# A change to a kernel

A Trainium2 kernel in raw Bass. Each change is traced through the code before it is run; then its result is given, and at the end why.

## The inputs

The reference program's inputs, by name, type and shape:

~~~text
x: float32 [16, 112, 256]
ctx_1024: float32 [16, 375, 256]
L0_attn_wq: float32 [256, 64]
L0_attn_bq: float32 [64]
L0_attn_wk: float32 [256, 64]
L0_attn_bk: float32 [64]
L0_attn_wv: float32 [256, 64]
L0_attn_bv: float32 [64]
L0_attn_wo: float32 [64, 256]
L0_attn_bo: float32 [256]
L0_xattn_Wqkv: float32 [256, 768]
L0_xattn_bqkv: float32 [768]
L0_xattn_Wqkv_aux: float32 [256, 768]
L0_xattn_bqkv_aux: float32 [768]
L0_xattn_Wo: float32 [256, 256]
L0_xattn_bo: float32 [256]
L0_xattn_g: float32 [16]
L0_ffn_W_exp: float32 [256, 1024]
L0_ffn_b_exp: float32 [1024]
L0_ffn_up_weights: float32 [10, 512, 2, 2]
L0_ffn_up_bias: float32 [1024]
L0_ffn_down_weights: float32 [10, 512, 2, 2]
L0_ffn_W_con: float32 [1024, 256]
L0_ffn_b_con: float32 [256]
L0_ffn_down_bias: float32 [256]
L1_attn_qkv_w: float32 [768, 256]
L1_attn_out_w: float32 [256, 256]
L1_xattn_W_q: float32 [256, 256]
L1_xattn_W_kv: float32 [256, 512]
L1_ffn_w_gate: float32 [704, 256]
L1_ffn_w_up: float32 [704, 256]
L1_ffn_w_down: float32 [256, 704]
~~~

## The kernel

This version passes the check below. Parts that the changes do not touch are left out, as marked.

~~~python
from contextlib import ExitStack
import concourse.bass as bass
from concourse import mybir
F32 = mybir.dt.float32
BF16 = mybir.dt.bfloat16
I32 = mybir.dt.int32
ACT = mybir.ActivationFunctionType
ALU = mybir.AluOpType
AX = mybir.AxisListType
B, T, D = 16, 112, 256
TC, KT = 375, 125
NK = TC // KT
KD = D // 128
G = 4
NG = B // G
H, HD = 16, 16
# ... lines 17 to 20 left out
BLK = 16
# ... lines 22 to 31 left out
NORMS = {"f": NG, "r": NG + B, "c": 2 * NG + B, "m": 2 * NG + 2 * B}
class Sems:
    def __init__(self, nc, ctx):
        self.nc, self.ctx, self.made = nc, ctx, {}
# ... lines 36 to 43 left out
def build(nc, a, c, out):
    with ExitStack() as ctx:
        def sb(name, shape, dt=F32):
            return ctx.enter_context(nc.sbuf_tensor(name, shape, dt))
        def ps(name, shape, dt=F32):
            return ctx.enter_context(nc.psum_tensor(name, shape, dt))
        s = Sems(nc, ctx)
        PS = ps("PS", [128, 4, 512])
        PT = ps("PT", [128, 2, 512])
        PO = ps("PO", [128, 2, 512])
        X = sb("X", [T, B, D])
        ident = sb("ident", [128, 128])
# ... lines 56 to 60 left out
        headsum = sb("headsum", [128, 128])
# ... lines 62 to 98 left out
        c_wq = sb("c_wq", [128, KD, D])
        c_wk = sb("c_wk", [128, KD, D])
        c_wv = sb("c_wv", [128, KD, D])
# ... lines 102 to 115 left out
        xn = sb("xn", [T, G, D])
        xnT = sb("xnT", [128, KD, G * T])
# ... lines 118 to 120 left out
        eps_rms = sb("eps_rms", [128, 1])
        qT = sb("qT", [128, KD, 4 * T])
        kT = sb("kT", [128, KD, T + TC])
        vv = sb("vv", [KT, NK + 1, H, HD + 1])
        qm = sb("qm", [128, H, T])
        ctxT = [sb("ctxT%d" % i, [128, KD, TC]) for i in range(2)]
# ... lines 127 to 141 left out
        rms = big[:, 2 * NK * 8 * T:2 * NK * 8 * T + KD * (T + TC)].rearrange("p (k t) -> p k t", k=KD)
        def ln_vector(v, n, src, w, nb, dst=None):
            ln_measure(v, n, src, w, nb)
            ln_apply(v, n, src, w, nb, dst)
        def ln_measure(v, n, src, w, nb=1):
# ... lines 147 to 154 left out
        def ln_apply(v, n, src, w, nb=1, dst=None):
# ... lines 156 to 160 left out
        def ln_scalar(act, n, w, nb):
            act.wait_ge(s("ln_meanvar"), w + NORMS[n])
            act.activation(logvar[:, 0:nb], meanvar[:, 0:nb, 1], ACT.Ln,
                           bias=eps_ln[0:T, :]).then_inc(s("ln_logvar"), 1)
            act.wait_ge(s("ln_logvar"), w + NORMS[n])
            act.activation(rstd[:, 0:nb], logvar[:, 0:nb], ACT.Exp,
                           scale=-0.5).then_inc(s("ln_rstd"), 1)
# ... lines 168 to 174 left out
        def take_wait(gp, at=0):
            gp.tensor_tensor(tick_g[:, at:at + 1], tick_g[:, 3:4], tick_g[:, 4:5], ALU.add)
        def ours(g):
            return 0 <= g < NG
        def p1_vector(v):
# ... lines 180 to 258 left out
            v.memset(PO[:, 0, :], 0.0).then_inc(s("x_tables"), 1)
# ... lines 260 to 268 left out
        def p1_scalar(act):
            def norm_in(g):
                act.wait_ge(s("n_measured"), 2 * g + 2)
                act.activation(n_logvar[:], n_meanvar[:, :, 1], ACT.Ln, bias=eps_ln[0:T, :]).then_inc(s("n_scale"), 1)
                act.wait_ge(s("n_scale"), 2 * g + 1)
                act.activation(n_rstd[:], n_logvar[:], ACT.Exp, scale=-0.5).then_inc(s("n_scale"), 1)
            def norm_out(g):
                act.wait_ge(s("ln_meanvar"), g + 1)
                act.activation(logvar[:], meanvar[:, :, 1], ACT.Ln, bias=eps_ln[0:T, :]).then_inc(s("ln_logvar"), 1)
                act.wait_ge(s("ln_logvar"), g + 1)
                act.activation(rstd[:], logvar[:], ACT.Exp, scale=-0.5).then_inc(s("ln_rstd"), 1)
            def apply_out(g):
                act.wait_ge(s("ln_less"), g + 1)
                for j in range(G):
                    last = act.activation(xnallg[:, g, j, :], Xg[:, g, j, :], ACT.Identity, scale=rstd[:, j:j + 1],
                                          bias=y_less[:, j:j + 1])
                last.then_inc(s("ln_xn"), 1)
            def turned_in(g):
                act.wait_ge(s("n_tr"), g + 1)
                act.activation(xnT[:], PS[:, 0:KD, 0:G * T], ACT.Copy).then_inc(s("n_xnT"), 1)
            norm_in(0)
            act.wait_ge(s("ld_qkv"), 16 * 5)
            act.activation(a_bqs[:], a_bqk[:, 0:1], ACT.Copy, scale=HS ** -0.5).then_inc(s("gate"), 1)
# ... lines 292 to 294 left out
            for g in range(NG + 1):
                if g < 2:
                    norm_in(g + 2)
                if g == NG - 1:
                    act.wait_ge(s("ld_w"), 16 * NW)
                    for i, sign in enumerate((1.0, -1.0)):
                        act.activation(x_gate[:, i, :], x_g[:], ACT.Exp, scale=sign).then_inc(s("gate"), 1)
                if ours(g):
                    act.wait_ge(s("a_qkv"), g + 1)
                    act.activation(qT[0:HS, 0, 0:G * T], PS[0:HS, 2, 0:G * T], ACT.Identity, scale=HS ** -0.5,
                                   bias=a_bqs[:]).then_inc(s("a_q"), 1)
                if ours(g - 1):
                    act.wait_ge(s("a_ptr"), g)
                    act.activation(p1pT, PT[0:T, 1, 0:G * T], ACT.Copy).then_inc(s("a_pT"), 1)
                if ours(g - 2):
                    norm_out(g - 2)
                if ours(g - 1):
                    act.wait_ge(s("a_z"), g)
                    act.activation(p1z, PO[0:HS, 1, 0:G * T], ACT.Copy).then_inc(s("a_zT"), 1)
# ... lines 314 to 324 left out
        def p1_tensor(pe):
            def inputs(g):
                pe.wait_ge(s("n_xn"), g + 1)
                for k in range(KD):
                    for j in range(G):
                        last = pe.transpose(PS[:, k, j * T:(j + 1) * T], xnallg[:, g, j, k * 128:(k + 1) * 128], ident[0:T, 0:T])
                last.then_inc(s("n_tr"), 1)
# ... lines 332 to 351 left out
            def scores(g):
                pe.wait_ge(s("a_q"), g + 1)
                pe.wait_ge(s("a_k"), g + 1)
                pe.matmul(PT[0:T, 0, 0:G * T].rearrange("p (j n) -> p j n", j=G), identb[:], bcast(causalb[:], 1, G),
                          start=True, stop=False, skip_group_check=True)
                for j in range(G):
                    last = pe.matmul(PT[0:T, 0, j * T:(j + 1) * T], qT[0:HS, 0, j * T:(j + 1) * T],
                                     kT[0:HS, 0, j * T:(j + 1) * T], start=False, stop=j == G - 1, skip_group_check=True)
                last.then_inc(s("a_scores"), 1)
# ... lines 361 to 394 left out
        def ctx_load(sp, read, each):
            for i in range(2):
                if read == "c_vp":
                    sp.wait_ge(s("x_vp"), (B - 1 + i) * 3)
                sp.dma_start(ctxT[i][:], a["ctx_1024"][i]).then_inc(s("ctx%d" % i), 16)
            with sp.Fori(0, (B - 2) // 2, 1) as q:
                for i in range(2):
# ... lines 402 to 408 stand in the diff
                body(c * 2 + 3, 0, True, True, True)
            body(B, 1, False, True, True)
            body(B + 1, 0, False, False, True)
        NU = 8
        NB2 = NK + 1
        ke = [big[:, i * KD * 2 * (T + TC):(i + 1) * KD * 2 * (T + TC)].rearrange("p (m e k) -> p m e k", m=KD, e=2) for i in range(2)]
# ... lines 415 to 429 left out
        def rounds2(engine, body, after_first=None):
# ... lines 431 to 441 left out
        def p2_tensor(pe):
            def unit(r, par, i):
# ... lines 444 to 457 left out
                if has(r):
                    for g in minor:
                        rows = slice(32 * g, 32 * g + 32)
                        last = pe.matmul(PS[0:T, g, 0:T + TC], q[rows, m, e, :], k[rows, m, e, :], start=True, stop=True)
                if has(r - 1):
                    for t in range(NB2):
                        n = KT if t < NK else T
                        lo = T + t * KT if t < NK else 0
                        for g in major:
                            rows = slice(32 * g, 32 * g + 32)
# ... lines 468 to 471 left out
            def weighted(b, par, m, e):
# ... lines 473 to 478 left out
                for t in range(NB2):
                    n = KT if t < NK else T
                    at = (2 * e + (1 if t < NK else 0)) * T
# ... lines 482 to 485 left out
            def queries(b, m):
                for k in range(KD):
                    pe.matmul(PH[:, 0:T], x_w[:, k, m * 128:(m + 1) * 128], xnT[:, k, 0:T], start=k == 0, stop=k == KD - 1)
                for k in range(KD):
                    last = pe.matmul(PH[:, T:2 * T], x_w[:, k, D + m * 128:D + (m + 1) * 128], xnT[:, k, 0:T],
                                     start=k == 0, stop=k == KD - 1)
                last.then_inc(s("x_qk"), 1)
            def keys(b, par, m):
                for k in range(KD):
                    last = pe.matmul((F1, F0)[m][:, 0:TC], x_wa[:, k, m * 128:(m + 1) * 128], ctxT[par][:, k, :],
                                     start=k == 0, stop=k == KD - 1)
                last.then_inc(s("x_ka"), 1)
# ... lines 498 to 513 left out
            def body(r, par):
# ... lines 515 to 595 left out
        def p2_scalar(act, norm_out, apply_out):
# ... lines 597 to 608 left out
            def queries_keys(b, par, m):
                act.wait_ge(s("x_qk"), b * 2 + (m + 1))
                for e in range(2):
                    last = act.activation(qe[par][:, m, e, :], PH[:, 0:T], ACT.Identity,
                                          scale=pmask[:, 2 + e:3 + e], bias=x_qb[:, m, e:e + 1])
                last.then_inc(s("x_q"), 1)
                for e in range(2):
                    last = act.activation(ke[par][:, m, e, 0:T], PH[:, T:2 * T], ACT.Identity,
                                          scale=pmask[:, e:e + 1], bias=x_kb[:, 0, m, e:e + 1])
                last.then_inc(s("x_k"), 1)
            def context_keys(b, par, m):
                act.wait_ge(s("x_ka"), b * 2 + (m + 1))
                for e in range(2):
                    act.activation(ke[par][:, m, e, T:T + TC], (F1, F0)[m][:, 0:TC], ACT.Identity,
                                   scale=pmask[:, e:e + 1], bias=x_kb[:, 1, m, e:e + 1]).then_inc(s("x_k"), 1)
            def body(r, par):
                exponentials(r, 0)
                if has(r - 2):
                    sums_out(r - 2, 1)
                if has(r):
                    queries_keys(r, par, 1)
                exponentials(r, 1)
                if has(r):
                    context_keys(r, par, 1)
                exponentials(r, 2)
                if has(r - 3):
                    ln_scalar(act, "f", r - 2, 1)
                    ln_shift(act, "f", r - 2)
                exponentials(r, 3)
                if has(r - 3):
                    act.activation(xnall[0:T, r - 3, :], X[:, r - 3, :], ACT.Identity, scale=rstd[:, 0:1],
                                   bias=ln_less[:, 1:2]).then_inc(s("ln_xn"), 1)
                exponentials(r, 4)
                if has(r - 1):
                    sums_out(r - 1, 0)
                exponentials(r, 5)
                exponentials(r, 6)
                if has(r + 1):
                    queries_keys(r + 1, 1 - par, 0)
                exponentials(r, 7)
                if has(r + 1):
                    context_keys(r + 1, 1 - par, 0)
# ... lines 651 to 662 left out
            act.activation(xnall[0:T, B - 1, :], X[:, B - 1, :], ACT.Identity, scale=rstd[:, 0:1],
                           bias=ln_less[:, 1:2]).then_inc(s("ln_xn"), 1)
        def p2_vector(v, norm_out):
# ... lines 666 to 679 left out
            def outputs(b, m):
                at = b * 8 + 4 * m
                bank = (F0, F1)[m][0:T, :].rearrange("p (e w r x) -> p e w r x", e=2, w=2, r=4)
# ... lines 683 to 690 left out
            def body(r, par):
                vals = vals2[par]
# ... lines 693 to 754 left out
        def p2_gpsimd(gp, fold):
            def rows(b):
                if b % G == 0:
                    gp.wait_ge(s("ln_xn"), b // G + 1)
                gp.tensor_copy(xn[:, b % 2, :], xnall[0:T, b, :]).then_inc(s("x_xs"), 1)
# ... lines 760 to 776 left out
        def p3_tensor(pe):
            pe.wait_ge(s("f_ready"), 1)
            def inputs(g):
                pe.wait_ge(s("f_xs"), g + 1)
                for k in range(KD):
                    for j in range(G):
                        last = pe.transpose(PT[:, k, j * T:(j + 1) * T], xn[:, j, k * 128:(k + 1) * 128],
                                            ident[0:T, 0:T])
                last.then_inc(s("f_tr"), 1)
# ... lines 786 to 815 left out
        def p3_scalar(act):
# ... lines 817 to 819 left out
            def hidden(g):
                act.preload_act_table(ACT.Gelu)
                for t in range(NHT):
                    act.wait_ge(s("f_hp"), g * NHT + (t + 1))
                    act.activation(hT[:, t, :], PS[:, t % 4, 0:G * T], ACT.Gelu,
                                   bias=f_hb[:, t:t + 1]).then_inc(s("f_h"), 1)
# ... lines 826 to 829 left out
            for g in range(4):
                rows = slice(32 * g, 32 * g + 32)
# ... lines 832 to 837 left out
        def p3_vector(v):
            def quantize_weights(c):
                src = m_raw[:, c, :].rearrange("p (n e) -> p n e", e=BLK)
# ... lines 841 to 852 left out
            def turned(g):
                v.wait_ge(s("f_tr"), g + 2)
                v.tensor_copy(xnT[:], PT[:, :, 0:G * T]).then_inc(s("f_xnT"), 1)
# ... lines 856 to 870 left out
        def p3_gpsimd(gp):
            gp.wait_ge(s("x_xtr"), B)
            gp.sem_inc(s("f_tr"), 1)
            with gp.Fori(0, NG, 1) as g:
                w = g + 1
                gp.wait_ge(s("ln_xn"), g * G + (G + NORMS["f"]))
                gp.wait_ge(s("f_tr"), w)
                take_wait(gp)
                gp.tensor_copy(xn[:], xnallg[:, g, :, :]).then_inc(s("f_xs"), 1)
                gp.tensor_tensor(Xg[:, g, :, :], Xg[:, g, :, :], bcast(f_bo[:], 1, G), ALU.add).then_inc(s("f_xb"), 1)
        at = 0
# ... lines 882 to 889 left out
        IN4, TURN4, SUM4, MIX4 = PT[:, 0, :], PT[:, 1, :], PO[:, 0, :], PO[:, 1, :]
        def rounds4(engine, body, behind_first):
            for r in range(-2, 4):
                body(r, r % 2)
                if r == 0:
                    behind_first()
            with engine.Fori(0, (B - 6) // 2, 1) as c:
                body(c * 2 + 4, 0)
# ... lines 898 to 903 stand in the diff
                    cols = slice(32 * i, min(32 * i + 32, T))
                    for g in range(4):
                        rows = slice(32 * g, 32 * g + 32)
                        pe.matmul(PS[0:T, g, 0:4 * T].rearrange("p (j n) -> p j n", j=4)[:, :, cols], mask4[rows, 0 if turn else 1, i, :],
                                  bcast(eye4[rows, 0:cols.stop - cols.start], 1, 4), start=i == 0, stop=False, skip_group_check=True)
                for m in range(KD):
                    for e in range(2):
                        j = 2 * m + e
                        for g in range(4):
                            rows = slice(32 * g, 32 * g + 32)
# ... lines 914 to 924 left out
            def turned():
                for j in range(4):
                    last = pe.transpose(TURN4[0:T, j * 128:(j + 1) * 128], oT4[:, j * T:(j + 1) * T], ident[:])
                last.then_inc(s("r_tr"), 1)
            def body(r, par):
                if isinstance(r, int) and r in (-2, -1):
                    contract(r + 2)
# ... lines 932 to 937 stand in the diff
                    at_least(pe, "r_oev", r - 1)
                    if not has(r):
                        pe.wait_ge(s("r_kt_out"), B)
                    turned()
                if has(r + 1):
                    at_least(pe, "r_xnT", r + 2)
# ... lines 944 to 952 left out
                if isinstance(r, int) and r == 0:
                    contract(3)
                if has(r - 1):
                    at_least(pe, "r_x", r - 2)
                    if isinstance(r, int) and r == 1:
# ... lines 958 to 963 stand in the diff
                        last = pe.matmul(MIX4[0:T, 0:D], xnT[:, k, 0:T], r_w[:, k, 2 * D:3 * D], start=k == 0, stop=k == KD - 1)
                    last.then_inc(s("r_vp"), 1)
                if has(r):
                    at_least(pe, "r_max", r + 1)
                    for j in range(4):
                        last = pe.transpose(IN4[:, j * T:(j + 1) * T], nm2[:, j // 2, j % 2, :, :].rearrange("p r x -> p (r x)"),
                                            ident[0:T, 0:T])
                    last.then_inc(s("r_nt"), 1)
                if has(r - 2):
                    at_least(pe, "r_o", (r - 2) * 2 + 2)
                    at_least(pe, "r_vals", r + 2 if has(r + 1) else B)
                    for k in range(KD):
# ... lines 976 to 981 stand in the diff
                        at_least(pe, "r_vals", r + 2)
                    for k in range(KD):
                        last = pe.transpose(MIX4[:, (KD + k) * T:(KD + k + 1) * T], xn[:, 0, k * 128:(k + 1) * 128], ident[0:T, 0:T])
                    last.then_inc(s("r_xtr"), 1)
                if isinstance(r, int) and r == -1:
                    contract(2)
                if has(r + 1):
                    at_least(pe, "r_rope", (r + 1) * 2 + 2)
                    at_least(pe, "r_o", (r - 2) * 2 + 2)
                    for j in range(4):
                        last = pe.transpose(TURN4[:, j * T:(j + 1) * T], turned4[:, j * 128:(j + 1) * 128], ident[0:T, 0:T])
                    last.then_inc(s("r_kt"), 1)
                if has(r - 2):
                    at_least(pe, "r_oTc", r - 1)
                    at_least(pe, "r_oev", r if has(r - 1) else B)
# ... lines 997 to 1006 stand in the diff
                    act.wait_ge(s("r_st"), r)
# ... lines 1008 to 1013 stand in the diff
                if has(r + 1):
                    act.wait_ge(s("r_vp"), r + 2)
                    act.activation(vals4[1 - par][0:T, NK, :, 0:HD], MIX4[0:T, 0:D].rearrange("p (h e) -> p h e", h=H),
                                   ACT.Copy).then_inc(s("r_vals"), 1)
                if has(r + 2):
                    act.wait_ge(s("r_xtr"), r + 3)
# ... lines 1020 to 1025 stand in the diff
                if has(r + 1):
                    act.wait_ge(s("r_kt"), r + 2)
                    for e in range(2):
                        act.activation(q4[1 - par][:, :, e, :], TURN4[:, 0:2 * T].rearrange("p (m t) -> p m t", m=KD), ACT.Copy,
                                       scale=pmask[:, 2 + e:3 + e])
                        last = act.activation(k4[1 - par][:, :, e, :], TURN4[:, 2 * T:4 * T].rearrange("p (m t) -> p m t", m=KD),
                                              ACT.Identity, scale=pmask[:, e:e + 1], bias=pmask[:, 4 + e:5 + e])
# ... lines 1033 to 1038 stand in the diff
                bank = TURN4[0:T, :].rearrange("p (m e g x) -> p m e g x", m=KD, e=2, g=4)
                rd = rden[:, 0, :].rearrange("p (m e g) -> p m e g", m=KD, e=2)
                v.reciprocal(rden[:, 0, :], TURN4[0:T, :].rearrange("p (h x) -> p h x", h=H)[:, :, HD]).then_inc(s("r_o"), 1)
                v.wait_ge(s("r_o"), b * 2 + 1)
                for m in range(KD):
                    last = v.tensor_tensor(o_main[:, 8 * m:8 * m + 8, :].rearrange("p (g e) d -> p e g d", e=2), bank[:, m, :, :, 0:HD],
# ... lines 1045 to 1050 stand in the diff
                    add(2)
                if has(r - 2):
                    outputs(r - 2)
                if has(r + 1):
                    v.wait_ge(s("r_qk"), r + 2)
                    pairs = IN4[0:T, 0:2 * D].rearrange("p (h i w) -> p h i w", i=HD // 2, w=2)
                    sines = rope[:, 1, :].rearrange("p (i w) -> p i w", w=2)
                    swapped = rot[:, 1, :].rearrange("p (h i w) -> p h i w", i=HD // 2, w=2)
                    v.tensor_tensor(rot[:, 0, :].rearrange("p (h d) -> p h d", d=HD), IN4[0:T, 0:2 * D].rearrange("p (h d) -> p h d", d=HD),
                                    bcast(rope[:, 0, :], 1, 2 * H), ALU.mult)
                    for w in range(2):
                        last = v.tensor_tensor(swapped[:, :, :, w], pairs[:, :, :, 1 - w], bcast(sines[:, :, w], 1, 2 * H), ALU.mult)
                    last.then_inc(s("r_rope"), 1)
                    v.wait_ge(s("r_rope"), (r + 1) * 2 + 1)
                    v.tensor_tensor(turned4, rot[:, 0, :], rot[:, 1, :], ALU.add).then_inc(s("r_rope"), 1)
                if has(r):
                    v.wait_ge(s("r_s"), r + 1)
                    for e in range(2):
                        last = v.tensor_reduce(nm2[:, :, e, :, 16 * (1 - e)].rearrange("p m r -> p r m"),
                                               PS[0:T, :, 0:4 * T].rearrange("p r (m e k) -> p r m e k", m=KD, e=2)[:, :, :, e, :],
                                               AX.X, ALU.max, negate=True)
                    last.then_inc(s("r_max"), 1)
                if isinstance(r, int) and r == 0:
                    add(3)
                if has(r - 3):
                    ln_apply(v, "c", lambda j: X[:, r - 3, :], r - 2, dst=lambda j: xnall[0:T, r - 3, :])
                if has(r):
# ... lines 1078 to 1083 stand in the diff
                    v.wait_ge(s("r_x"), r - 1)
                    v.memset(tick_v[:, 1:2], 0.0)
                    ln_measure(v, "c", lambda j: X[:, r - 2, :], r - 1)
            v.memset(vv[:, :, :, HD:HD + 1], 1.0)
            v.memset(vv_b[:, :, :, HD:HD + 1], 1.0).then_inc(s("r_ones"), 1)
            v.wait_ge(s("r_ones"), 1)
            def last_norm():
                v.wait_ge(s("f_x"), B)
# ... lines 1092 to 1097 stand in the diff
                gp.wait_ge(s("r_xtr"), b)
                take_wait(gp)
                gp.tensor_copy(xn[:, 0, :], xnall[0:T, b, :]).then_inc(s("r_xs"), 1)
            gp.wait_ge(s("ln_xn"), NORMS["c"] - 1)
            gp.wait_ge(s("f_tr"), NG + 1)
            take_wait(gp)
            gp.tensor_copy(xn[:, 0, :], xnall[0:T, 0, :]).then_inc(s("r_xs"), 1)
            with gp.Fori(1, B - G, 1) as b:
                rows(b)
            gp.wait_ge(s("ln_xn"), NORMS["c"])
            with gp.Fori(B - G, B, 1) as b:
                rows(b)
        qm_flat = qm[:].rearrange("p h t -> p (h t)")
        q5 = [qm_flat[:, i * KD * 2 * T:(i + 1) * KD * 2 * T].rearrange("p (m e t) -> p m e t", m=KD, e=2) for i in range(2)]
        in5 = ((q5[0], kT, vv), (q5[1], kT_b, vv_b))
        oT5 = qm_flat[:, 8 * T:12 * T]
# ... lines 1114 to 1128 stand in the diff
                    for g in range(2):
                        for c in range(4):
                            at = (2 * m + g) * T
                            h = 4 * g + c
                            last = pe.matmul(PO[32 * c:32 * c + HD + 1, 0, at:at + T], v[:, t, 8 * m + h, :],
                                             prob5[:, n, h // 2, h % 2 * T:(h % 2 + 1) * T],
# ... lines 1135 to 1143 stand in the diff
                last.then_inc(s("c_xtr"), 1)
            def turned(r):
                pe.wait_ge(s("c_oT"), r - 1)
                for g in range(4):
                    last = pe.transpose(PO[0:T, 0, g * 128:(g + 1) * 128], oT5[:, g * T:(g + 1) * T], ident[:])
                last.then_inc(s("c_back"), 1)
            def keys(ct, m):
                for k in range(KD):
                    pe.matmul((BANK_A, BANK_B)[m][:, T:T + TC], c_wk[:, k, m * 128:(m + 1) * 128], ct[:, k, :],
                              start=k == 0, stop=k == KD - 1)
            def queries(r, m):
                for k in range(KD):
                    last = pe.matmul((BANK_A, BANK_B)[m][:, 0:T], c_wq[:, k, m * 128:(m + 1) * 128], xnT[:, k, 0:T],
                                     start=k == 0, stop=k == KD - 1)
                last.then_inc(s("c_qk"), 1)
            def squares(r, m):
                pe.wait_ge(s("c_sq"), r * 2 + (m + 1))
                if m == 1:
                    pe.wait_ge(s("c_ln"), r * 2 + 1)
                pe.matmul(PH[:, 0:T + TC], headsum[:], sq[:, m, :], start=True, stop=True).then_inc(s("c_hs"), 1)
            def values(r, ct):
                pe.wait_ge(s("c_ln"), r * 2 + 2)
                for t in range(2):
                    for k in range(KD):
                        last = pe.matmul(PH[0:KT, t * D:(t + 1) * D], ct[:, k, t * KT:(t + 1) * KT],
                                         c_wv[:, k, :], start=k == 0, stop=k == KD - 1)
                last.then_inc(s("c_vp"), 1)
                pe.wait_ge(s("c_k"), r * 2 + 1)
                for k in range(KD):
                    last = pe.matmul(BANK_A[0:KT, 0:D], ct[:, k, 2 * KT:3 * KT], c_wv[:, k, :],
                                     start=k == 0, stop=k == KD - 1)
                last.then_inc(s("c_vp"), 1)
            def body(r, own, ins, heads, outs):
                q, k, v = in5[own]
                q2, k2, _ = in5[1 - own]
                ct = ctxT[1 - own]
                if ins:
                    inputs(r)
                if outs:
                    turned(r)
                if ins:
                    pe.wait_ge(s("ctx%d" % (1 - own)), r * 8 + (16 if own else 8) + 8 * B)
                    keys(ct, 0)
                if heads:
                    pe.wait_ge(s("c_probs"), (r - 1) * 3 + 1)
                    pe.wait_ge(s("c_qm"), (r - 1) * 2 + 2)
                    pe.wait_ge(s("c_k"), (r - 1) * 2 + 2)
                    scores(q, k, 1)
# ... lines 1192 to 1197 stand in the diff
                    queries(r, 0)
                    keys(ct, 1)
                    queries(r, 1)
                    squares(r, 0)
                if heads:
                    pe.wait_ge(s("c_probs"), (r - 1) * 3 + 2)
                    weighted(v, 1)
                if ins:
                    squares(r, 1)
                if heads:
                    scores(q, k, 2)
                if ins:
                    values(r, ct)
                if heads:
                    pe.wait_ge(s("c_probs"), (r - 1) * 3 + 3)
                    weighted(v, 2)
                if ins:
                    pe.wait_ge(s("c_qm"), r * 2 + 1)
                    pe.wait_ge(s("c_k"), r * 2 + 1)
                    scores(q2, k2, 0)
            rounds(pe, body)
        def p5_scalar(act):
            def exponentials(r, j):
                act.wait_ge(s("c_scores"), (r - 1) * 3 + (j + 1))
# ... lines 1222 to 1255 stand in the diff
                v.reciprocal(rden[:, 0, :], o5[:, :, HD]).then_inc(s("c_o"), 1)
                v.wait_ge(s("c_o"), (r - 2) * 2 + 1)
                v.tensor_tensor(o_main[:], o5[:, :, 0:HD], bcast(rden[:, 0, :], 2, HD), ALU.mult).then_inc(s("c_o"), 1)
# ... lines 1259 to 1261 left out
            def quantize_tokens(b):
                src = xnall[0:T, b, :].rearrange("p (n e) -> p n e", e=BLK)
                for k in range(NQX):
                    if k == 0:
                        v.wait_ge(s("ln_xn"), b + (1 + NORMS["m"]))
                        v.memset(tick_v[:, 2:3], 0.0)
                    else:
                        v.wait_ge(s("m_tokens"), b * NQX + k)
                    quantize_step(v, k, src, src, m_rs[0:T, 0:D // BLK], m_sc[0:T, 0:D // BLK],
                                  *twork).then_inc(s("m_tokens"), 1)
# ... lines 1272 to 1279 stand in the diff
                    v.memset(tick_v[:, 1:2], 0.0)
                    ln_measure(v, "m", lambda j: X[:, r - 2, :], r - 1)
                    ln_apply(v, "m", lambda j: X[:, r - 2, :], r - 1, dst=lambda j: xnall[0:T, r - 2, :])
# ... lines 1283 to 1298 stand in the diff
                if not first:
                    gp.wait_ge(s("c_xtr"), b)
                    take_wait(gp)
                gp.tensor_copy(xn[:, 0, :], xnall[0:T, b, :]).then_inc(s("c_xs"), 1)
                for m in range(KD):
# ... lines 1304 to 1311 stand in the diff
            body(B - 1, in5[1][0])
        def quantize_step(v, k, src, dst, rs, sc, xr, magic):
            if k == 0:
                return v.tensor_reduce(sc, src, AX.X, ALU.max, apply_absolute_value=True)
# ... lines 1316 to 1338 left out
        RING = 8 * T
        xqT = big[:, 7424:7424 + KD * RING].rearrange("p (k q) -> p k q", k=KD)
        rows8 = [w.rearrange("p a b -> p (a b)").rearrange("p (i d) -> p i d", d=D) for w in (f_turned[:], f_coef[:])]
        def rows(i):
# ... lines 1343 to 1358 left out
        def p6_tensor(pe):
            def tokens(i):
# ... lines 1361 to 1364 left out
                for n, b in enumerate(els):
                    for k in range(KD):
                        at = (k * len(els) + n) * T
                        last = pe.transpose(PO[:, 1, at:at + T], xnall[0:T, b, k * 128:(k + 1) * 128], ident[0:T, 0:T])
                last.then_inc(s("m_tr"), 1)
            def product(i, gu, h):
                at = 128 * i % RING
# ... lines 1372 to 1414 left out
        def p6_scalar(act):
            def tokens(i):
                els = fresh(i)
                at, n = els[0] % 8 * T, len(els) * T
# ... lines 1419 to 1421 left out
            def gate(i):
                act.wait_ge(s("m_g"), i + 1)
                act.activation(gated.rearrange("p (i n) -> p i n", i=2), PS[:, 0:2, 0:FH], ACT.Silu).then_inc(s("m_silu"), 1)
# ... lines 1425 to 1439 left out
        def p6_vector(v):
            def hidden(i):
                for h in range(2):
# ... lines 1443 to 1445 left out
                    v.tensor_tensor(prod[:, h * FH:(h + 1) * FH], PS[:, 2 + h, 0:FH], gated[:, h * FH:(h + 1) * FH],
                                    ALU.mult).then_inc(s("m_h"), 1)
# ... lines 1448 to 1456 left out
            def add(i):
# ... lines 1458 to 1460 left out
                v.tensor_tensor(rows(i), PO[:, 0, 0:D], rows(i), ALU.add).then_inc(s("m_x"), 1)
# ... lines 1462 to 1466 left out
        NS, NST = 7, 10
        NF = 2 * NST
# ... lines 1469 to 1477 left out
        class Fold:
            def __init__(self, gp):
                self.gp, self.done = gp, 0
            def load(self, i):
                src = a["L0_ffn_up_weights"][i] if i < NST else a["L0_ffn_down_weights"][NF - 1 - i]
# ... lines 1483 to 1562 left out
        def setup_loads_2(sp):
# ... lines 1564 to 1570 left out
            for w, src in ((c_wk, a["L1_xattn_W_kv"][0]), (c_wv, a["L1_xattn_W_kv"][1]), (c_wq, a["L1_xattn_W_q"]),
                           (r_w, a["L1_attn_qkv_w"]), (r_wo, a["L1_attn_out_w"])):
                sp.dma_start(w[:], src.rearrange("(k p) n -> p k n", p=128)).then_inc(s("ld_r"), 16)
        def loads_3(sp):
# ... lines 1575 to 1580 left out
            for dst, src in ((gu[:, 0:n // 128, :], gate[0:n].rearrange("(t p) d -> p t d", p=128)),
# ... lines 1582 to 1585 left out
                sp.dma_start(dst, src).then_inc(s("ld_d"), 16)
# ... lines 1587 to 1611 left out
        def p6_weights_vector(v):
# ... lines 1613 to 1615 left out
            v.tensor_copy(m_wd[0:64, 5, :], PO[0:64, 0, D:2 * D]).then_inc(s("m_wdcopy"), 1)
        PH = PO[:, 1, :]
# ... lines 1618 to 1620 left out
        sq = sb("sq", [128, KD, T + TC])
# ... lines 1622 to 1628 left out
        def _(sp):
            with nc.allow_non_contiguous_dma(reason="small biases, feature on partition"):
# ... lines 1631 to 1642 left out
                for t, src in ((x_w, a["L0_xattn_Wqkv"]), (x_wa, a["L0_xattn_Wqkv_aux"][:, D:3 * D]), (x_wo, a["L0_xattn_Wo"])):
                    sp.dma_start(t[:], src.rearrange("(k p) n -> p k n", p=128)).then_inc(s("ld_w"), 16)
# ... lines 1645 to 1648 left out
                sp.dma_start(x_bva[:], a["L0_xattn_bqkv_aux"][2 * D:3 * D].partition_broadcast(KT)).then_inc(s("ld_w"), 16)
                sp.dma_start(x_bo[:], a["L0_xattn_bo"].partition_broadcast(T)).then_inc(s("ld_w"), 16)
                sp.dma_start(x_g[:], a["L0_xattn_g"].partition_broadcast(KT)).then_inc(s("ld_w"), 16)
# ... lines 1652 to 1655 left out
            for b, tok, i, at in pieces():
                sp.wait_ge(s("c_x"), b + 1)
                sp.dma_start(rows(i)[at, :], X[tok, b, :]).then_inc(s("m_rows"), 16)
# ... lines 1659 to 1695 left out
        def _(v):
            v.memset(eps_ln[:], LN_EPS).then_inc(s("consts"), 1)
            v.memset(tick_a[:], 0.0)
            v.memset(eps_rms[:], RMS_EPS).then_inc(s("consts"), 1)
            v.memset(PT[:], 0.0).then_inc(s("consts"), 1)
            v.wait_ge(s("ld_x0"), 16)
            norm_out = p1_vector(v)
            p2_vector(v, norm_out)
# ... lines 1704 to 1710 stand in the diff
            p6_vector(v)
        @block.tensor
        def _(pe):
# ... lines 1714 to 1744 left out
def kernel(**inputs):
# ... lines 1746 to 1751 left out
    inputs = dict(inputs)
# ... lines 1753 to 1755 left out
        inputs[name] = _np.asarray(inputs[name]).T
# ... lines 1757 to 1767 left out
~~~

## The check

Each version is built for the chip and then run in the instruction-level simulator with its race detector on. The run must end, and the outputs must be finite and agree with the reference within bounds. A version can fail by a data race, a semaphore race, a deadlock, NaN or inf, wrong values, a read of memory that it has not written, or a refusal by the build. The simulator fills memory that was never written with NaN and refuses most reads of bytes that still belong to an earlier tile.

## Change 1, to the kernel above

~~~diff
--- before.py
+++ after.py
@@ -402,7 +402,6 @@
                     sp.wait_ge(s(read), q * (2 * each) + (i + 1) * each)
                     sp.dma_start(ctxT[i][:], a["ctx_1024"][q * 2 + (2 + i)]).then_inc(s("ctx%d" % i), 16)
         def rounds(engine, body):
-            body(0, 1, True, False, False)
             body(1, 0, True, True, False)
             with engine.Fori(0, (B - 2) // 2, 1) as c:
                 body(c * 2 + 2, 1, True, True, True)
@@ -898,6 +897,47 @@
                 body(c * 2 + 5, 1)
             for r in range(B - 2, B + 2):
                 body(r, r % 2)
+        KEYS5, SQ5, VAL5 = (PT[:, 0, :], PS[:, 3, :]), (PS[:, 0, :], PS[:, 1, :]), PS[:, 2, :]
+        class First5:
+            def __init__(self, pe):
+                self.pe = pe
+            def inputs(self):
+                self.pe.wait_ge(s("c_xs"), 1)
+                for k in range(KD):
+                    last = self.pe.transpose(MIX4[:, (KD + k) * T:(KD + k + 1) * T], xn[:, 0, k * 128:(k + 1) * 128], ident[0:T, 0:T])
+                last.then_inc(s("c_xtr"), 1)
+            def keys(self, m):
+                if m == 0:
+                    self.pe.wait_ge(s("ctx0"), 8 + 8 * B)
+                for k in range(KD):
+                    self.pe.matmul(KEYS5[m][:, T:T + TC], c_wk[:, k, m * 128:(m + 1) * 128], ctxT[0][:, k, :],
+                                   start=k == 0, stop=k == KD - 1)
+            def queries(self, m):
+                self.pe.wait_ge(s("c_xnT"), 1)
+                for k in range(KD):
+                    last = self.pe.matmul(KEYS5[m][:, 0:T], c_wq[:, k, m * 128:(m + 1) * 128], xnT[:, k, 0:T],
+                                          start=k == 0, stop=k == KD - 1)
+                last.then_inc(s("c_qk"), 1)
+            def squares(self, m):
+                self.pe.wait_ge(s("c_sq"), m + 1)
+                self.pe.matmul(SQ5[m][:, 0:T + TC], headsum[:], sq[:, m, :], start=True, stop=True).then_inc(s("c_hs"), 1)
+            def values(self):
+                for t in range(2):
+                    for k in range(KD):
+                        last = self.pe.matmul(VAL5[0:KT, t * D:(t + 1) * D], ctxT[0][:, k, t * KT:(t + 1) * KT], c_wv[:, k, :],
+                                              start=k == 0, stop=k == KD - 1)
+                last.then_inc(s("c_vp"), 1)
+            def scores(self):
+                self.pe.wait_ge(s("c_k"), 1)
+                for k in range(KD):
+                    last = self.pe.matmul(KEYS5[0][0:KT, 0:D], ctxT[0][:, k, 2 * KT:3 * KT], c_wv[:, k, :],
+                                          start=k == 0, stop=k == KD - 1)
+                last.then_inc(s("c_vp"), 1)
+                self.pe.wait_ge(s("c_qm"), 1)
+                self.pe.wait_ge(s("c_ln"), 2)
+                self.pe.wait_ge(s("c_k"), 2)
+                self.pe.wait_ge(s("c_vals"), 1)
+                scores5(self.pe, *in5[0][0:2], 0)
         def p4_tensor(pe, contract):
             def masked(left, right, turn):
                 for i in range(4):
@@ -932,6 +972,11 @@
                 if has(r - 1):
                     at_least(pe, "r_shift", r)
                     masked(k4[1 - par], q4[1 - par], True).then_inc(s("r_st"), 1)
+                if isinstance(r, int) and r == B:
+                    pe.wait_ge(s("r_vals"), B)
+                    pe.wait_ge(s("r_xnT"), B)
+                    first.inputs()
+                    first.keys(0)
                 if has(r):
                     at_least(pe, "r_kt_out", r + 1)
                 if has(r - 2):
@@ -958,6 +1003,10 @@
                         pe.wait_ge(s("f_x"), B)
                     at_least(pe, "r_vals", r)
                     weighted(vals4[1 - par])
+                if isinstance(r, int) and r == B:
+                    first.queries(0)
+                if isinstance(r, int) and r == B + 1:
+                    first.squares(0)
                 if has(r + 1):
                     at_least(pe, "r_oTc", r - 2)
                     for k in range(KD):
@@ -976,6 +1025,12 @@
                         last = pe.transpose(MIX4[:, k * T:(k + 1) * T], o_main[:].rearrange("p h e -> p (h e)")[:, k * 128:(k + 1) * 128],
                                             ident[0:T, 0:T])
                     last.then_inc(s("r_otr"), 1)
+                if isinstance(r, int) and r == B:
+                    pe.wait_ge(s("r_probs"), B)
+                    first.keys(1)
+                if isinstance(r, int) and r == B + 1:
+                    first.squares(1)
+                    first.values()
                 if has(r + 2):
                     at_least(pe, "r_xs", r + 3)
                     if has(r + 1):
@@ -997,10 +1052,25 @@
                     for k in range(KD):
                         last = pe.matmul(SUM4[0:T, 0:D], oT[:, k, :], r_wo[:, k, :], start=k == 0, stop=k == KD - 1)
                     last.then_inc(s("r_op"), 1)
+                if isinstance(r, int) and r == B:
+                    first.queries(1)
+                if isinstance(r, int) and r == B + 1:
+                    first.scores()
+            first = First5(pe)
             pe.wait_ge(s("r_ones"), 1)
             pe.wait_ge(s("ld_r"), 16 * 5)
             pe.wait_ge(s("r_mask"), 1)
             rounds4(pe, body, lambda: None)
+        def squares5(act, r, m):
+            act.wait_ge(s("c_qk"), r * 2 + (m + 1))
+            src = KEYS5[m] if isinstance(r, int) and r == 0 else PT[:, m, :]
+            act.activation(sq[:, m, :], src[:, 0:T + TC], ACT.Square).then_inc(s("c_sq"), 1)
+        def norms5(act, r, m):
+            act.wait_ge(s("c_hs"), r * 2 + (m + 1))
+            src = SQ5[m] if isinstance(r, int) and r == 0 else PH
+            act.activation(rms[:, m, :], src[:, 0:T + TC], ACT.Ln, scale=1.0 / HD, bias=eps_rms[:]).then_inc(s("c_ln"), 1)
+            act.wait_ge(s("c_ln"), r * 2 + (m + 1))
+            act.activation(rms[:, m, :], rms[:, m, :], ACT.Exp, scale=-0.5).then_inc(s("c_rs"), 1)
         def p4_scalar(act):
             def body(r, par):
                 if has(r - 1):
@@ -1008,6 +1078,9 @@
                     act.activation(prob4.rearrange("p g j q -> p g (j q)"), PS[0:T, :, 0:4 * T], ACT.Exp).then_inc(s("r_probs"), 1)
                 if has(r - 3):
                     ln_scalar(act, "c", r - 2, 1)
+                if isinstance(r, int) and r == B + 1:
+                    squares5(act, 0, 1)
+                    norms5(act, 0, 0)
                 if has(r - 1):
                     act.wait_ge(s("r_pv"), r)
                     act.activation(oT4, SUM4[:, 0:4 * T], ACT.Copy).then_inc(s("r_oev"), 1)
@@ -1020,6 +1093,10 @@
                 if has(r - 2):
                     act.wait_ge(s("r_otr"), r - 1)
                     act.activation(oT[:].rearrange("p k t -> p (k t)"), MIX4[:, 0:KD * T], ACT.Copy).then_inc(s("r_oTc"), 1)
+                if isinstance(r, int) and r == B:
+                    squares5(act, 0, 0)
+                if isinstance(r, int) and r == B + 1:
+                    norms5(act, 0, 1)
                 if has(r + 2):
                     act.activation(xnT[:, :, 0:T], MIX4[:, KD * T:2 * KD * T].rearrange("p (k t) -> p k t", k=KD),
                                    ACT.Copy).then_inc(s("r_xnT"), 1)
@@ -1033,6 +1110,23 @@
                     last.then_inc(s("r_kt_out"), 1)
             rounds4(act, body, lambda: ln_scalar(act, "r", NG, G))
             ln_scalar(act, "c", B, 1)
+        def inputs5(v, r):
+            at = KD * T if isinstance(r, int) and r == 0 else 0
+            v.wait_ge(s("c_xtr"), r + 1)
+            v.tensor_copy(xnT[:, :, 0:T], PH[:, at:at + KD * T].rearrange("p (k t) -> p k t", k=KD)).then_inc(s("c_xnT"), 1)
+        def scaled5(v, r, m, k2):
+            v.wait_ge(s("c_rs"), r * 2 + (1 + m))
+            if not (isinstance(r, int) and r == 0):
+                v.wait_ge(s("c_qm"), r * 2)
+            bank = KEYS5[m] if isinstance(r, int) and r == 0 else PT[:, m, :]
+            v.tensor_tensor(qT[:, m, 0:T], bank[:, 0:T], rms[:, m, 0:T], ALU.mult).then_inc(s("c_q"), 1)
+            v.tensor_tensor(k2[:, m, T:T + TC], bank[:, T:T + TC], rms[:, m, T:T + TC], ALU.mult).then_inc(s("c_k"), 1)
+        def values5(v, r, vals):
+            src = VAL5 if isinstance(r, int) and r == 0 else PH
+            v.wait_ge(s("c_vp"), r * 2 + 1)
+            v.tensor_copy(vals[:, 0:2, :, 0:HD], src[0:KT, :].rearrange("p (t h e) -> p t h e", t=2, h=H)).then_inc(s("c_vals"), 1)
+            v.wait_ge(s("c_vp"), r * 2 + 2)
+            v.tensor_copy(vals[:, 2, :, 0:HD], PT[0:KT, 0, 0:D].rearrange("p (h e) -> p h e", h=H)).then_inc(s("c_vals"), 1)
         def p4_vector(v, add):
             def outputs(b):
                 v.wait_ge(s("r_tr"), b + 1)
@@ -1045,6 +1139,8 @@
                                            bcast(rd[:, m, :, :], 3, HD), ALU.mult)
                 last.then_inc(s("r_o"), 1)
             def body(r, par):
+                if isinstance(r, int) and r == B:
+                    inputs5(v, 0)
                 if isinstance(r, int) and r in (-2, -1):
                     add(r + 2)
                 if isinstance(r, int) and r == 0:
@@ -1078,6 +1174,8 @@
                     v.wait_ge(s("r_nt"), r + 1)
                     q = q4[par].rearrange("p m e t -> p (m e t)")
                     v.tensor_tensor(q, IN4[:, 0:4 * T], q, ALU.add).then_inc(s("r_shift"), 1)
+                if isinstance(r, int) and r == B + 1:
+                    scaled5(v, 0, 0, kT)
                 if has(r - 2):
                     v.wait_ge(s("r_op"), r - 1)
                     v.tensor_tensor(X[:, r - 2, :], SUM4[0:T, 0:D], X[:, r - 2, :], ALU.add).then_inc(s("r_x"), 1)
@@ -1092,6 +1190,8 @@
                 v.memset(tick_v[:, 1:2], 0.0)
                 ln_vector(v, "r", lambda j: Xg[:, NG - 1, j, :], NG, G, dst=lambda j: xnallg[:, NG - 1, j, :])
             rounds4(v, body, last_norm)
+            scaled5(v, 0, 1, kT)
+            values5(v, 0, vv)
             ln_apply(v, "c", lambda j: X[:, B - 1, :], B, dst=lambda j: xnall[0:T, B - 1, :])
         def p4_gpsimd(gp):
             def rows(b):
@@ -1114,15 +1214,17 @@
         prob5 = big[0:KT, 0:KD * NK * 8 * T].rearrange("p (n r q) -> p n r q", n=KD * NK, r=4)
         BANK_A, BANK_B = PT[:, 0, :], PT[:, 1, :]
         STEPS5 = ((0, 1), (2, 3), (4, 5))
+        def scores5(pe, q, k, j):
+            for at, n in enumerate(STEPS5[j]):
+                m, t = n // NK, n % NK
+                for r in range(4):
+                    rows = slice(32 * r, 32 * r + 32)
+                    last = pe.matmul(PS[0:KT, r, at * 2 * T:(at + 1) * 2 * T], k[rows, m, T + t * KT:T + (t + 1) * KT],
+                                     q[rows, m, :, :].rearrange("p e t -> p (e t)"), start=True, stop=True)
+            last.then_inc(s("c_scores"), 1)
         def p5_tensor(pe):
             def scores(q, k, j):
-                for at, n in enumerate(STEPS5[j]):
-                    m, t = n // NK, n % NK
-                    for r in range(4):
-                        rows = slice(32 * r, 32 * r + 32)
-                        last = pe.matmul(PS[0:KT, r, at * 2 * T:(at + 1) * 2 * T], k[rows, m, T + t * KT:T + (t + 1) * KT],
-                                         q[rows, m, :, :].rearrange("p e t -> p (e t)"), start=True, stop=True)
-                last.then_inc(s("c_scores"), 1)
+                scores5(pe, q, k, j)
             def weighted(v, j):
                 for n in STEPS5[j]:
                     m, t = n // NK, n % NK
@@ -1135,9 +1237,8 @@
                                              start=n == 0 and g == 0, stop=t == NK - 1, skip_group_check=True)
                 last.then_inc(s("c_pv"), 1)
             def inputs(r):
-                if not (isinstance(r, int) and r == 0):
-                    pe.wait_ge(s("c_k"), r * 2)
-                    pe.wait_ge(s("c_vals"), r * 2)
+                pe.wait_ge(s("c_k"), r * 2)
+                pe.wait_ge(s("c_vals"), r * 2)
                 pe.wait_ge(s("c_xs"), r + 1)
                 for k in range(KD):
                     last = pe.transpose(PH[:, k * T:(k + 1) * T], xn[:, 0, k * 128:(k + 1) * 128], ident[0:T, 0:T])
@@ -1192,6 +1293,8 @@
                     pe.wait_ge(s("c_vals"), (r - 1) * 2 + 2)
                     if outs:
                         pe.wait_ge(s("c_o"), (r - 2) * 2 + 2)
+                    else:
+                        pe.wait_ge(s("r_x"), B)
                     weighted(v, 0)
                 if ins:
                     pe.wait_ge(s("c_xnT"), r + 1)
@@ -1222,34 +1325,24 @@
                 n = STEPS5[j][0]
                 act.activation(prob5[:, n:n + 2, :, :], PS[0:KT, :, 0:4 * T].rearrange("p r (n q) -> p n r q", n=2),
                                ACT.Exp).then_inc(s("c_probs"), 1)
-            def squares(r, m):
-                act.wait_ge(s("c_qk"), r * 2 + (m + 1))
-                act.activation(sq[:, m, :], (BANK_A, BANK_B)[m][:, 0:T + TC], ACT.Square).then_inc(s("c_sq"), 1)
-            def norms(r, m):
-                act.wait_ge(s("c_hs"), r * 2 + (m + 1))
-                act.activation(rms[:, m, :], PH[:, 0:T + TC], ACT.Ln, scale=1.0 / HD, bias=eps_rms[:]).then_inc(s("c_ln"), 1)
-                act.wait_ge(s("c_ln"), r * 2 + (m + 1))
-                act.activation(rms[:, m, :], rms[:, m, :], ACT.Exp, scale=-0.5).then_inc(s("c_rs"), 1)
             def body(r, own, ins, heads, outs):
                 if heads:
                     exponentials(r, 0)
                     exponentials(r, 1)
                 if ins:
-                    squares(r, 0)
+                    squares5(act, r, 0)
                 if outs:
                     ln_scalar(act, "m", r - 1, 1)
                 if ins:
-                    squares(r, 1)
-                    norms(r, 0)
-                    norms(r, 1)
+                    squares5(act, r, 1)
+                    norms5(act, r, 0)
+                    norms5(act, r, 1)
                 if heads:
                     exponentials(r, 2)
                     act.wait_ge(s("c_pv"), (r - 1) * 3 + 3)
                     act.activation(oT5, PO[:, 0, 0:4 * T], ACT.Copy).then_inc(s("c_oT"), 1)
             rounds(act, body)
         def p5_vector(v):
-            v.memset(PO[:, 0, :], 0.0).then_inc(s("c_ones"), 1)
-            v.wait_ge(s("c_ones"), 1)
             def outputs(r):
                 v.wait_ge(s("c_back"), r - 1)
                 o5 = PO[0:T, 0, :].rearrange("p (h e) -> p h e", h=H)
@@ -1272,8 +1365,7 @@
             def body(r, own, ins, heads, outs):
                 _, k2, vals = in5[1 - own]
                 if ins:
-                    v.wait_ge(s("c_xtr"), r + 1)
-                    v.tensor_copy(xnT[:, :, 0:T], PH[:, 0:KD * T].rearrange("p (k t) -> p k t", k=KD)).then_inc(s("c_xnT"), 1)
+                    inputs5(v, r)
                 if outs:
                     outputs(r)
                     v.wait_ge(s("c_x"), r - 1)
@@ -1283,16 +1375,8 @@
                     quantize_tokens(r - 2)
                 if ins:
                     for m in range(KD):
-                        v.wait_ge(s("c_rs"), r * 2 + (1 + m))
-                        if not (isinstance(r, int) and r == 0):
-                            v.wait_ge(s("c_qm"), r * 2)
-                        bank = (BANK_A, BANK_B)[m]
-                        v.tensor_tensor(qT[:, m, 0:T], bank[:, 0:T], rms[:, m, 0:T], ALU.mult).then_inc(s("c_q"), 1)
-                        v.tensor_tensor(k2[:, m, T:T + TC], bank[:, T:T + TC], rms[:, m, T:T + TC], ALU.mult).then_inc(s("c_k"), 1)
-                    v.wait_ge(s("c_vp"), r * 2 + 1)
-                    v.tensor_copy(vals[:, 0:2, :, 0:HD], PH[0:KT, :].rearrange("p (t h e) -> p t h e", t=2, h=H)).then_inc(s("c_vals"), 1)
-                    v.wait_ge(s("c_vp"), r * 2 + 2)
-                    v.tensor_copy(vals[:, 2, :, 0:HD], BANK_A[0:KT, 0:D].rearrange("p (h e) -> p h e", h=H)).then_inc(s("c_vals"), 1)
+                        scaled5(v, r, m, k2)
+                    values5(v, r, vals)
             rounds(v, body)
         def p5_gpsimd(gp):
             def body(b, q, first=False):
@@ -1304,8 +1388,11 @@
                     gp.wait_ge(s("c_q"), b * 2 + (m + 1))
                     gp.tensor_tensor(q[:, m, :, :], bcast(qT[:, m, 0:T], 1, 2), bcast(pmask[:, 2:4], 2, T),
                                      ALU.mult).then_inc(s("c_qm"), 1)
+            gp.wait_ge(s("ln_xn"), NORMS["c"] + 1)
+            gp.wait_ge(s("r_xtr"), B)
+            take_wait(gp)
+            body(0, in5[0][0], True)
             gp.wait_ge(s("ln_xn"), NORMS["m"])
-            body(0, in5[0][0], True)
             with gp.Fori(1, B - 1, 2) as b:
                 body(b, in5[1][0])
                 body(b + 1, in5[0][0])
@@ -1704,7 +1791,6 @@
             v.wait_ge(s("x_x"), B)
             add = p3_vector(v)
             p4_vector(v, add)
-            v.wait_ge(s("r_x"), B)
             p5_vector(v)
             v.wait_ge(s("c_x"), B)
             p6_weights_vector(v)
~~~

### Trace

1. The hunks in order.
   - `rounds` loses `body(0, 1, True, False, False)`.
   - `KEYS5` (PT0, PS3), `SQ5` (PS0, PS1), `VAL5` (PS2) and class `First5` are new.
   - p4_tensor issues First5 pieces at r==B and r==B+1.
   - `squares5`, `norms5`, `inputs5`, `scaled5`, `values5` are hoisted, with a case for r==0; `scores5` is hoisted without one. ACT and Vector call the first five in p4.
   - p5 PE `inputs` loses its r==0 exemption, and `weighted(v, 0)` gains a wait on `r_x` B.
   - p5_vector loses its memset of PO0 (`c_ones`). The block loses `v.wait_ge(s("r_x"), B)`.
   - gpsimd runs `body(0, ...)` earlier, behind `ln_xn` NORMS["c"]+1 and `r_xtr` B.

2. Can gpsimd's early copy read a wrong xnall or overwrite a live xn? NORMS["c"] = 2*4+16 = 24. The "c" norm of element 0 brings `ln_xn` to 25, which is the value awaited. The last p4 copy in xn[:,0] is element 15, and its PE transpose is the 16th `r_xtr`, also awaited. Both ends hold.

3. `First5.inputs` at r=16 writes MIX4 columns 224..447, in bank PO1 = PH.
   - Earlier ACT readers are the `r_vals` and `r_xnT` copies. PE waits for both at B.
   - The `oT` copy of element 13 was awaited at r=15 by `at_least(pe, "r_oTc", r - 1)`, that is 14.
   - `inputs5` reads offset KD*T = 224, the same columns. PE next writes MIX4 in the `r_otr` block, after `first.queries(0)` has waited `c_xnT` 1. PE and Vector therefore never share bank PO1 here.
   - `inputs5` overwrites xnT. Its last p4 matmul precedes the c_xtr transposes, and the `r_vals` 16 wait covers that matmul's completion.

4. keys(0) writes PT0 columns 112..486 at r=16. The last Vector read of IN4 is `r_shift` 16, awaited just above by `at_least(pe, "r_shift", r)`. Does `turned()` at r=17 destroy keys(1)? It writes TURN4 = PT1, whereas `KEYS5[1]` is PS[:, 3, :]. No overlap.

5. keys(1) writes PS3 behind `pe.wait_ge(s("r_probs"), B)`. The last ACT exponential over all four PS banks is then over. The Vector max read is older, ordered by `r_max`. queries(1) follows in PS3 columns 0..111; its start clears only bits, and the keys group is finished. SQ5 and VAL5 fill PS0, PS1 and PS2 in round 17. ACT reads of PS3 meet PE writes only in other banks.

6. `First5.scores` reuses PT0 after `c_k` 1: Vector has read q and k there, and ACT's square came earlier (`c_sq` 1). It then writes all PS banks: PS0 and PS1 are released by `c_ln` 2, PS2 by `c_vals` 1, PS3 by `c_k` 2. STEPS5[0] uses m=0 alone, so `c_qm` 1 is enough. Every bank is accounted for.

7. The context wait: old expression `r * 8 + (16 if own else 8) + 8 * B` at r=0, own=1 gives 144; the new wait is `8 + 8 * B` = 136.
   - ctx0 receives 8 loads of 16 in phase 2, so 128, and the first phase-5 load raises it to 144.
   - 136 thus cannot be met before that ninth load begins completing.
   - On the chip it is unsound: the Trainium skill's page on DMA says only the full 16 means all data landed, because each SDMA engine posts its own +1.
   - If completion is delivered as one +16 step, 136 is met only by 144, and the order equals the old one. No printed line shows how the simulator delivers it.
   - This remains an open risk, not a certain failure.

8. Deadlock, round 16.
   - PE inputs needs `c_xs` 1, which rests on norms from round 3 and `r_xtr` 16 from round 13.
   - Vector starts with inputs5, whose c_xtr comes before any PE wait on Vector's round 16.
   - PE does weighted, queries(0), otr, keys(1), the output product, queries(1).
   - ACT does the exponential, the oT4 copy, the oT copy, then squares5(0), whose c_qk 1 is already issued.

9. Round 17.
   - ACT: squares5(1) needs c_qk 2 from round 16. norms5(0) needs c_hs 1, which PE issues after `turned` and `c_sq` 1. Then the oT copy and norms5(1).
   - Vector runs outputs(15) before scaled5(0), so `r_o` reaches PE's otr first. scaled5(0) needs c_rs 1, which ACT gives before its oT wait.
   - PE squares(1) comes after otr, then values, then the product for `r_op`, then scores.
   - Vector takes `r_op`, `r_x`, the measure, scaled5(1) and values5. PE's second c_vp needs only c_k 1 and precedes the c_k 2 wait. gpsimd's c_qm 1 needs c_q 1. No cycle appears.

10. Do the new writes reach live phase-4 scratch? Lines 882 to 889, which place q4, k4, prob4 and oT4, are left out. The rms write follows `c_hs` 1, which PE issues in round 17 after masked, weighted and `turned`, the last reads of those operands. q5 and kT writes come later still. values5 writes vv slots 0 to 2, while the printed ACT write of phase 4 uses slot NK = 3.

11. The removed memset: p5 `weighted` fills 17 rows of each quadrant, and ACT copies all of PO[:, 0, 0:4 * T].
   - The bank was written whole by the p1 memset `v.memset(PO[:, 0, :], 0.0)`, then only by finite sums. Nothing is unwritten.
   - Leftover rows become columns 17..31 after the transpose, and `o5` reads 0..16.
   - The first matmul in each quadrant has start true at n==0, g==0, so the bits clear there.
   - WAR with the last SUM4 read is closed by `pe.wait_ge(s("r_x"), B)` in the `else`, for r=1.

12. The removed Vector wait on `r_x` B: round 17 of p4 already runs `v.wait_ge(s("r_x"), r - 1)` = 16. In p5 r=1, inputs(1) waits `c_k` 2 and `c_vals` 2, so PT0 is free; PT1 was released by the last `r_o`. PH's last ACT read was awaited through `r_oTc`. ctx0's reload waits on c_vp, still two per element.

13. Build: PE outputs stay within one bank (487 or 512 columns). The gpsimd operands are SBUF. Names defined later, such as `scores5`, `in5` and `PH`, are closures called only inside the blocks.

14. Ranking: the one weak line is the 136 on ctx0, which would be a data race if partial DMA increments are modelled. With whole steps of 16 it orders the same load as before. The riskiest other access, scores over PS, is closed by its four waits. A pass is forecast, with B as the alternative.

Verdict before the run: it passes the check (chance of passing: 66 in 100).

### Result

The version failed with a semaphore race.

~~~text
SemaphoreRace: PE (I-6749) waits for semaphore $112 ctx0 >= 136, which can be met part-way through SP (I-141) (incremented it to 144): on hardware the wait may pass before all of it has landed.
~~~

## Trying a fix

Step 7 already found this fault. The 136 in the message is `8 + 8 * B` in `First5.keys`, and the 144 is the ninth +16 on ctx0, which the replaced wait asked for. The count must be `16 + 8 * B`; no other printed ctx wait has the slip.

~~~diff
--- before.py
+++ after.py
@@ -909,5 +909,5 @@
             def keys(self, m):
                 if m == 0:
-                    self.pe.wait_ge(s("ctx0"), 8 + 8 * B)
+                    self.pe.wait_ge(s("ctx0"), 16 + 8 * B)
                 for k in range(KD):
                     self.pe.matmul(KEYS5[m][:, T:T + TC], c_wk[:, k, m * 128:(m + 1) * 128], ctxT[0][:, k, :],
~~~

With B = 16 the wait becomes 144, the full count of the ninth ctx0 load. The next ctx0 load waits for `c_vp` 2, which PE gives only after this wait, so it cannot add to the count early. The load itself needs nothing from phase 5, so no deadlock is added. What remains is a fault the early stop hid, most likely an overlap of `rms`, `sq` or `kT` with phase-4 scratch placed in left-out lines. Chance of passing: 80 in 100.

The patched version passed the check.

The run confirms that 144 removes the reported race and that no second fault stops the check; the patched version was not run on a chip. The patch cures the fault: it asks for the whole ninth load. It gives up no part of the change. The forecast's `c_vp` 2 relies on step 12's two per element, since the `ctx_load` call is left out. Its fear of a hidden overlap was not borne out.

## Why change 1 failed

The rule comes from the message and agrees with the Trainium skill's DMA page: the SDMA engines finish independently, and only the full 16 means that all data has landed. Before the change, the removed round's wait for the whole load protected the reader. The hand-written copy took the 8 of the other parity. A chip could be harmed: the `c_wk` matmuls may read part of `ctxT[0]` as the earlier context, giving finite, wrong values (not run).

The trace in hindsight. Step 7 found the line, both numbers and the rule, then left it as "an open risk, not a certain failure". It noted that no printed line shows how the simulator delivers completion, yet a pass was forecast on the chance of one +16 step, and step 14 named a data race as the alternative.

The stated check lists a semaphore race of its own. A wait inside one DMA's increment is what the skill page warns against, and step 7 had already computed the counts on both sides of it.

Step 7 is also loose in saying that the count cannot be met before the load "begins completing". The skill page says an HWDGE sequencer posts the remaining 16 − k at once, so with k of 8 or less the wait could pass with no data landed. The k of this load is not settled by the printed shapes.

No step named a second fault, and the patched version showed none.

To carry over. When a DMA wait with a parity-dependent threshold is copied out by hand for one round, evaluate the old expression at that round and check that the new constant is a sum of whole 16-count completions. A constant that falls inside one load's 16 is a fault even if only that load can reach it.
